# Split-precision transpose of the attention probabilities, with Pool, Vector and Scalar work reordered inside each attention slot

A Trainium2 kernel in raw Bass, reviewed for correctness before it was run.

## The reference

~~~python
import numpy as np
import jax
import jax.numpy as jnp
def _softmax(x, axis=-1):
    return jax.nn.softmax(x, axis=axis)
def _gelu(x):
    return jax.nn.gelu(x, approximate=True)
def _silu(x):
    return jax.nn.silu(x)
def _sigmoid(x):
    return jax.nn.sigmoid(x)
def _layernorm(x, axis=-1, eps=1e-05):
    m = jnp.mean(x, axis=axis, keepdims=True)
    v = jnp.var(x, axis=axis, keepdims=True)
    return (x - m) / jnp.sqrt(v + eps)
def _scatter_add(tgt, idx, src, axis=0):
    return tgt.at[idx].add(src)
def _segment_sum(src, seg, n):
    return jax.ops.segment_sum(src, seg, n)
kernel_name = 'mk_cond_resid_d4_seqx_r8_6bd789'
def setup_inputs(seed: int=0):
    np.random.seed(seed)
    _w = jnp.asarray
    def _rec_inputs():
        import jax
        import jax.numpy as jnp
        _rk = jax.random.key(seed)
        x = -0.000125 + 0.9999 * jax.random.normal(jax.random.fold_in(_rk, 1), (8, 128, 512), jnp.float32)
        _lenS = 128 - jax.random.randint(jax.random.fold_in(_rk, 7), (8,), 0, max(1, 128 // 4) + 1, jnp.int32)
        _lenS2 = 128 - jax.random.randint(jax.random.fold_in(_rk, 8), (8,), 0, max(1, 128 // 4) + 1, jnp.int32)
        itok_B_3_7 = jax.random.randint(jax.random.fold_in(_rk, 11), (8,), 3, 8, jnp.int32)
        pos_BxS = jnp.broadcast_to(jnp.arange(128, dtype=jnp.int32), (8, 128))
        itok_B_0_7 = jax.random.randint(jax.random.fold_in(_rk, 14), (8,), 0, 8, jnp.int32)
        itok_B_0_23 = jax.random.randint(jax.random.fold_in(_rk, 15), (8,), 0, 24, jnp.int32)
        _validS = jnp.arange(128)[None, :] < _lenS[:, None]
        _validS2 = jnp.arange(128)[None, :] < _lenS2[:, None]
        _causal = jnp.tril(jnp.ones((128, 128), dtype=bool))
        mask_BxS_bf1 = jnp.ones((8, 128), dtype=bool)
        return (x, itok_B_3_7, pos_BxS, itok_B_0_7, itok_B_0_23, mask_BxS_bf1)
    x, itok_B_3_7, pos_BxS, itok_B_0_7, itok_B_0_23, mask_BxS_bf1 = _rec_inputs()
    def _L0_cond_setup():
        import jax, jax.numpy as jnp
        import numpy as np
        MAX_LORAS, OUT, IN = (8, 512, 512)
        B, S = (4, 256)
        key = jax.random.key(seed)
        k1, k2, k3 = jax.random.split(key, 3)
        x = jax.random.normal(k1, (B, S, IN), dtype=jnp.float32)
        weight = jax.random.normal(k2, (MAX_LORAS, OUT, IN), dtype=jnp.float32) * 0.02
        adapter_ids = jax.random.randint(k3, (B,), 0, MAX_LORAS, dtype=jnp.int32)
        return {'x': x, 'weight': weight, 'adapter_ids': adapter_ids}
    _L0_cond_all = _L0_cond_setup()
    _L0_cond_in = {k: v for k, v in _L0_cond_all.items() if k in ('weight',)}
    del _L0_cond_all
    def _L1_cond_setup():
        import jax, jax.numpy as jnp
        import numpy as np
        H, HKV, D, HID = (32, 8, 128, 512)
        THETA = 500000.0
        NAD, R = (8, 16)
        BATCH, T = (4, 128)
        def apply_rope(x, positions, head_dim, theta):
            half = head_dim // 2
            freq = theta ** (-jnp.arange(half, dtype=jnp.float32) / half)
            ang = positions.astype(jnp.float32)[..., None] * freq
            cos = jnp.cos(ang)[:, :, None, :]
            sin = jnp.sin(ang)[:, :, None, :]
            x1, x2 = jnp.split(x, 2, axis=-1)
            out = jnp.concatenate([x1 * cos - x2 * sin, x2 * cos + x1 * sin], axis=-1)
            return out.astype(x.dtype)
        def lora_linear(x, w, a, b, adapter_indices):
            base = jnp.einsum('bti,io->bto', x, w)
            ax = jnp.einsum('bti,bir->btr', x, a[adapter_indices])
            return base + jnp.einsum('btr,bro->bto', ax, b[adapter_indices])
        key = jax.random.key(seed)
        ks = jax.random.split(key, 16)
        s = 0.02
        inp = {'x': jax.random.normal(ks[0], (BATCH, T, HID), jnp.float32), 'attention_mask': jnp.ones((BATCH, T), bool), 'positions': jnp.tile(jnp.arange(T, dtype=jnp.int32)[None, :], (BATCH, 1)), 'adapter_indices': jax.random.randint(ks[1], (BATCH,), 0, NAD, jnp.int32), 'wq': jax.random.normal(ks[2], (HID, H * D), jnp.float32) * s, 'wk': jax.random.normal(ks[3], (HID, HKV * D), jnp.float32) * s, 'wv': jax.random.normal(ks[4], (HID, HKV * D), jnp.float32) * s, 'wo': jax.random.normal(ks[5], (H * D, HID), jnp.float32) * s, 'aq': jax.random.normal(ks[6], (NAD, HID, R), jnp.float32) * 0.01, 'bq': jax.random.normal(ks[7], (NAD, R, H * D), jnp.float32) * 0.01, 'ak': jax.random.normal(ks[8], (NAD, HID, R), jnp.float32) * 0.01, 'bk': jax.random.normal(ks[9], (NAD, R, HKV * D), jnp.float32) * 0.01, 'av': jax.random.normal(ks[10], (NAD, HID, R), jnp.float32) * 0.01, 'bv': jax.random.normal(ks[11], (NAD, R, HKV * D), jnp.float32) * 0.01, 'ao': jax.random.normal(ks[12], (NAD, H * D, R), jnp.float32) * 0.01, 'bo': jax.random.normal(ks[13], (NAD, R, HID), jnp.float32) * 0.01}
        return inp
    _L1_cond_all = _L1_cond_setup()
    _L1_cond_in = {k: v for k, v in _L1_cond_all.items() if k in ('wq', 'wk', 'wv', 'wo', 'aq', 'bq', 'ak', 'bk', 'av', 'bv', 'ao', 'bo')}
    del _L1_cond_all
    def _L2_cond_setup():
        import jax, jax.numpy as jnp
        import numpy as np
        RANK = 16
        ALPHA = 16.0
        SCALING = ALPHA / RANK
        N_ADAPTERS = 8
        IN_F = 512
        OUT_F = 512
        BATCH = 4
        SEQ = 256
        key = jax.random.key(seed)
        kx, ka, kb, ki = jax.random.split(key, 4)
        x = jax.random.normal(kx, (BATCH, SEQ, IN_F), dtype=jnp.float32)
        A = jax.random.normal(ka, (N_ADAPTERS, OUT_F, RANK), dtype=jnp.float32) * 0.02
        B = jax.random.normal(kb, (N_ADAPTERS, RANK, IN_F), dtype=jnp.float32) * 0.02
        adapter_ids = jax.random.randint(ki, (BATCH,), 0, N_ADAPTERS, dtype=jnp.int32)
        return {'x': x, 'A': A, 'B': B, 'adapter_ids': adapter_ids}
    _L2_cond_all = _L2_cond_setup()
    _L2_cond_in = {k: v for k, v in _L2_cond_all.items() if k in ('A', 'B')}
    del _L2_cond_all
    def _L3_cond_setup():
        import jax, jax.numpy as jnp
        import numpy as np
        R = 16
        ALPHA = 32
        SCALING = ALPHA / R
        SLOTS = 32
        IN_F = 512
        OUT_F = 512
        B, T = (8, 128)
        key = jax.random.key(seed)
        k1, k2, k3, k4, k5, k6 = jax.random.split(key, 6)
        x = jax.random.normal(k1, (B, T, IN_F), dtype=jnp.float32)
        adapter_mapping = jax.random.randint(k2, (B,), 0, SLOTS, dtype=jnp.int32)
        W = jax.random.normal(k3, (OUT_F, IN_F), dtype=jnp.float32) * 0.02
        b = jax.random.normal(k4, (OUT_F,), dtype=jnp.float32) * 0.02
        lora_As = jax.random.normal(k5, (SLOTS, IN_F, R), dtype=jnp.float32) * 0.02
        lora_Bs = jax.random.normal(k6, (SLOTS, R, OUT_F), dtype=jnp.float32) * 0.02
        return {'x': x, 'adapter_mapping': adapter_mapping, 'W': W, 'b': b, 'lora_As': lora_As, 'lora_Bs': lora_Bs}
    _L3_cond_all = _L3_cond_setup()
    _L3_cond_in = {k: v for k, v in _L3_cond_all.items() if k in ('W', 'b', 'lora_As', 'lora_Bs')}
    del _L3_cond_all
    return {'x': x, 'itok_B_3_7': itok_B_3_7, 'pos_BxS': pos_BxS, 'itok_B_0_7': itok_B_0_7, 'itok_B_0_23': itok_B_0_23, 'mask_BxS_bf1': mask_BxS_bf1, 'L0_cond_weight': _L0_cond_in['weight'], 'L1_cond_wq': _L1_cond_in['wq'], 'L1_cond_wk': _L1_cond_in['wk'], 'L1_cond_wv': _L1_cond_in['wv'], 'L1_cond_wo': _L1_cond_in['wo'], 'L1_cond_aq': _L1_cond_in['aq'], 'L1_cond_bq': _L1_cond_in['bq'], 'L1_cond_ak': _L1_cond_in['ak'], 'L1_cond_bk': _L1_cond_in['bk'], 'L1_cond_av': _L1_cond_in['av'], 'L1_cond_bv': _L1_cond_in['bv'], 'L1_cond_ao': _L1_cond_in['ao'], 'L1_cond_bo': _L1_cond_in['bo'], 'L2_cond_A': _L2_cond_in['A'], 'L2_cond_B': _L2_cond_in['B'], 'L3_cond_W': _L3_cond_in['W'], 'L3_cond_b': _L3_cond_in['b'], 'L3_cond_lora_As': _L3_cond_in['lora_As'], 'L3_cond_lora_Bs': _L3_cond_in['lora_Bs']}
def reference(x, itok_B_3_7, pos_BxS, itok_B_0_7, itok_B_0_23, mask_BxS_bf1, L0_cond_weight, L1_cond_wq, L1_cond_wk, L1_cond_wv, L1_cond_wo, L1_cond_aq, L1_cond_bq, L1_cond_ak, L1_cond_bk, L1_cond_av, L1_cond_bv, L1_cond_ao, L1_cond_bo, L2_cond_A, L2_cond_B, L3_cond_W, L3_cond_b, L3_cond_lora_As, L3_cond_lora_Bs):
    import jax
    import jax.numpy as jnp
    def _L0_cond_ref(x, weight, adapter_ids):
        import jax, jax.numpy as jnp
        import numpy as np
        MAX_LORAS, OUT, IN = (8, 512, 512)
        B, S = (4, 256)
        w = weight[adapter_ids]
        return jnp.einsum('bsi,boi->bso', x, w)
    def _L1_cond_ref(x, attention_mask, positions, adapter_indices, wq, wk, wv, wo, aq, bq, ak, bk, av, bv, ao, bo):
        import jax, jax.numpy as jnp
        import numpy as np
        H, HKV, D, HID = (32, 8, 128, 512)
        THETA = 500000.0
        NAD, R = (8, 16)
        BATCH, T = (4, 128)
        def apply_rope(x, positions, head_dim, theta):
            half = head_dim // 2
            freq = theta ** (-jnp.arange(half, dtype=jnp.float32) / half)
            ang = positions.astype(jnp.float32)[..., None] * freq
            cos = jnp.cos(ang)[:, :, None, :]
            sin = jnp.sin(ang)[:, :, None, :]
            x1, x2 = jnp.split(x, 2, axis=-1)
            out = jnp.concatenate([x1 * cos - x2 * sin, x2 * cos + x1 * sin], axis=-1)
            return out.astype(x.dtype)
        def lora_linear(x, w, a, b, adapter_indices):
            base = jnp.einsum('bti,io->bto', x, w)
            ax = jnp.einsum('bti,bir->btr', x, a[adapter_indices])
            return base + jnp.einsum('btr,bro->bto', ax, b[adapter_indices])
        B, Tt, _ = x.shape
        G = H // HKV
        q = lora_linear(x, wq, aq, bq, adapter_indices).reshape(B, Tt, H, D)
        k = lora_linear(x, wk, ak, bk, adapter_indices).reshape(B, Tt, HKV, D)
        v = lora_linear(x, wv, av, bv, adapter_indices).reshape(B, Tt, HKV, D)
        q = apply_rope(q, positions, D, THETA)
        k = apply_rope(k, positions, D, THETA)
        qg = q.reshape(B, Tt, HKV, G, D)
        scale = 1.0 / np.sqrt(D)
        logits = jnp.einsum('bqhgd,bkhd->bhgqk', qg, k) * scale
        causal = jnp.tril(jnp.ones((Tt, Tt), bool))
        mask = causal[None, None, None] & attention_mask[:, None, None, None, :]
        logits = jnp.where(mask, logits, jnp.finfo(logits.dtype).min)
        p = jax.nn.softmax(logits, axis=-1)
        o = jnp.einsum('bhgqk,bkhd->bqhgd', p, v).reshape(B, Tt, H * D)
        return lora_linear(o, wo, ao, bo, adapter_indices)
    def _L2_cond_ref(x, A, B, adapter_ids):
        import jax, jax.numpy as jnp
        import numpy as np
        RANK = 16
        ALPHA = 16.0
        SCALING = ALPHA / RANK
        N_ADAPTERS = 8
        IN_F = 512
        OUT_F = 512
        BATCH = 4
        SEQ = 256
        B_sel = B[adapter_ids]
        A_sel = A[adapter_ids]
        Bx = jnp.einsum('bni,bri->bnr', x, B_sel)
        out = jnp.einsum('bnr,bor->bno', Bx, A_sel)
        return out * SCALING
    def _L3_cond_ref(x, adapter_mapping, W, b, lora_As, lora_Bs):
        import jax, jax.numpy as jnp
        import numpy as np
        R = 16
        ALPHA = 32
        SCALING = ALPHA / R
        SLOTS = 32
        IN_F = 512
        OUT_F = 512
        B, T = (8, 128)
        base_out = jnp.einsum('bti,oi->bto', x, W) + b
        A = lora_As[adapter_mapping]
        Bm = lora_Bs[adapter_mapping]
        lora_h = jnp.einsum('bti,bir->btr', x, A)
        lora_out = jnp.einsum('btr,bro->bto', lora_h, Bm)
        return base_out + lora_out * SCALING
    x = x + _L0_cond_ref(x, L0_cond_weight, itok_B_3_7)
    x = x + _L1_cond_ref(x, mask_BxS_bf1, pos_BxS, itok_B_0_7, L1_cond_wq, L1_cond_wk, L1_cond_wv, L1_cond_wo, L1_cond_aq, L1_cond_bq, L1_cond_ak, L1_cond_bk, L1_cond_av, L1_cond_bv, L1_cond_ao, L1_cond_bo)
    x = x + _L2_cond_ref(x, L2_cond_A, L2_cond_B, itok_B_3_7)
    x = x + _L3_cond_ref(x, itok_B_0_23, L3_cond_W, L3_cond_b, L3_cond_lora_As, L3_cond_lora_Bs)
    return x
_drawn_inputs = setup_inputs
def setup_inputs(seed=0):
    import zlib
    import numpy as np
    out = dict(_drawn_inputs(seed))
    spreads = {}
    factors = {'L1_cond_aq': 8.0,
     'L1_cond_bq': 8.0,
     'L1_cond_ak': 8.0,
     'L1_cond_bk': 8.0,
     'L1_cond_av': 8.0,
     'L1_cond_bv': 8.0,
     'L1_cond_ao': 8.0,
     'L1_cond_bo': 8.0,
     'L3_cond_b': 3.664}
    for name, (base, spread) in spreads.items():
        noise = np.random.default_rng([zlib.crc32(name.encode()), seed]).standard_normal(out[name].shape)
        drawn = base * np.exp(spread * noise) if base else spread * noise
        out[name] = jnp.asarray(drawn.astype(out[name].dtype))
    for name, factor in factors.items():
        out[name] = (out[name] * factor).astype(out[name].dtype)
    return out
~~~

## The kernel before

This version passed the check below.

Parts that the change does not touch are left out, as marked.

~~~python
from contextlib import ExitStack
import numpy as np
import concourse.bass as bass
from concourse import mybir
P = 128
F32 = mybir.dt.float32
F32R = mybir.dt.float32r
I32 = mybir.dt.int32
U8 = mybir.dt.uint8
ALU = mybir.AluOpType
ACT = mybir.ActivationFunctionType
NEG = -1.0e30
MAGIC = 1.5 * 2.0**23
TWO_PI = 2.0 * float(np.pi)
PI_A = 6.28125
PI_B = float(np.float32(np.floor((TWO_PI - PI_A) * 2.0**20) / 2.0**20))
PI_C = TWO_PI - PI_A - PI_B
PI_LIMIT = 3.1415925
THETA = 500000.0
HEAD_DIM = 128
R_PACK = 16
LORA_SCALE = 2.0
def program(nc, x, lora_ids, pos, attn_ids, slot_ids, mask, w0, wq, wk, wv, wo, aq, bq, ak, bk, av, bv, ao, bo,
            l2a, l2b, w3, b3, l3a, l3b, ident_c, causal_c, rope_c, gather_c, twin_c, out):
    B, T, HID = x.shape
    KC = HID // P
    D = P
    KVH = wk.shape[1] // D
    G = wq.shape[1] // wk.shape[1]
    R = aq.shape[2]
    NT = B * T
    assert R == R_PACK and KC * R * 2 == P
    HALF = B // 2
    HT = HALF * T
    PAIRS = B // 2
    GW = G * D
    bq_sel = nc.dram_tensor("bq_sel", (B, R, KVH * GW), F32, kind="Internal").ap()
    bkv_sel = nc.dram_tensor("bkv_sel", (B, R, 2, KVH * D), F32, kind="Internal").ap()
    ao_sel = nc.dram_tensor("ao_sel", (B, KVH * GW, R), F32, kind="Internal").ap()
    bo_sel = nc.dram_tensor("bo_sel", (B, R, HID), F32, kind="Internal").ap()
    l3b_sel = nc.dram_tensor("l3b_sel", (B, R, HID), F32, kind="Internal").ap()
    c_rows = nc.dram_tensor("c_rows", (B, R, HID), F32, kind="Internal").ap()
    m_rows = nc.dram_tensor("m_rows", (B, R, 2 * R), F32, kind="Internal").ap()
    k_rot = nc.dram_tensor("k_rot", (KVH, D, NT), F32, kind="Internal").ap()
    v_hi_d = nc.dram_tensor("v_hi_d", (KVH, T, B, D), F32, kind="Internal").ap()
    v_lo_d = nc.dram_tensor("v_lo_d", (KVH, T, B, D), F32, kind="Internal").ap()
    whole = ExitStack()
    with whole:
        def sb(ctx, name, shape, dt=F32):
            return ctx.enter_context(nc.sbuf_tensor(name, shape, dt))
        def ps(ctx, name, shape, dt=F32):
            return ctx.enter_context(nc.psum_tensor(name, shape, dt))
        def sem(ctx, name):
            return ctx.enter_context(nc.semaphore(name))
# ... lines 55 to 94 left out
        VB = KVH * D // GW
        raw_w_in = sem(attn, "raw_w_in")
        raw_b_in = sem(attn, "raw_b_in")
        UNITS = B
# ... lines 99 to 112 left out
        with ExitStack() as c:
# ... lines 114 to 161 left out
            TILES = 1 + KC
            with nc.Block() as block:
# ... lines 164 to 329 left out
                def _(dve):
# ... lines 331 to 340 left out
                    def split_x1(b):
                        dve.wait_ge(x1t_hi_done, b + 1)
                        cols = slice(b * T, (b + 1) * T)
                        dve.tensor_tensor(x1t_lo[:, :, cols], ps_x1[:, :, :], x1t_hi[:, :, cols].bitcast(F32),
                                          ALU.subtract).then_inc(x1t_lo_done, 1)
                    def split_a(b):
                        dve.wait_ge(a_hi_done, b + 1)
                        dve.tensor_tensor(a_lo[b % 2][:, :, :, :], a_raw[:, b, :, :, :], a_hi[b % 2][:, :, :, :].bitcast(F32),
                                          ALU.subtract).then_inc(a_lo_done, 1)
                    def pack_ax(b):
                        i = b % 2
# ... lines 352 to 358 left out
                        for quad in (1, 3):
                            dve.tensor_tensor(axn[i][:, :, quad, i, :], ps_a[:, :, :],
                                              axn[i][:, :, 0, i, :].bitcast(F32), ALU.subtract).then_inc(axn_done, 1)
                    steps = [0]
                    def step(instruction):
# ... lines 364 to 387 left out
                    def mask_table():
                        mb = maskbias[:, :, :].rearrange("p b t -> p (b t)")
                        step(dve.tensor_scalar(mb, mask_u8[:, :], -NEG, NEG, ALU.mult, ALU.add))
                        for b in range(B):
                            step(dve.tensor_tensor(maskbias[:, b, :], maskbias[:, b, :], causal[:, :], ALU.min))
                    def block_lo(first, last):
                        low = slice(P // 2, P)
                        for u in range(first, last):
                            dve.wait_ge(raw_hi_done, u + 1)
                            if u < KC:
                                dve.tensor_tensor(blk_lo[0][:, u, :], raw_w[:, u, :], blk_hi[0][:, u, :].bitcast(F32),
                                                  ALU.subtract).then_inc(raw_lo_done, 1)
                            else:
                                p = u - KC
                                dve.tensor_tensor(blk_b[0][low, p, :], raw_b[low, p, :], blk_b[0][low, p, :].bitcast(F32),
                                                  ALU.subtract).then_inc(raw_lo_done, 1)
                    def tables(b):
                        if b < 3:
# ... lines 406 to 461 left out
        with ExitStack() as c:
# ... lines 463 to 480 left out
            BLOCKS = 2 * VB
            VU = VB * UNITS
            with nc.Block() as block:
# ... lines 484 to 523 left out
                def _(act):
                    for n in range(BLOCKS * UNITS):
# ... lines 526 to 533 left out
                        if u < KC:
                            act.activation(blk_hi[i][:, u, :], raw_w[:, u, :], ACT.Copy).then_inc(raw_hi_done, 1)
                        else:
                            act.activation(blk_b[i][:, u - KC, :], raw_b[:, u - KC, :], ACT.Copy).then_inc(raw_hi_done, 1)
                        if n < VU:
                            act.wait_ge(p_ready, n + 1)
                            if n >= 2:
                                act.wait_ge(v_out[n % 2], 32 * (n // 2))
                            act.activation(v_hi[n % 2][:, :], ps_p[n % 4][:, :], ACT.Copy).then_inc(v_hi_done, 1)
                @block.vector
                def _(dve):
                    low = slice(P // 2, P)
                    for n in range(BLOCKS * UNITS + G):
                        blk, u = divmod(n, UNITS)
                        if blk < BLOCKS:
                            i = (blk + 1) % 2
                            dve.wait_ge(raw_hi_done, n + 1)
                            if u < KC:
                                dve.tensor_tensor(blk_lo[i][:, u, :], raw_w[:, u, :], blk_hi[i][:, u, :].bitcast(F32),
                                                  ALU.subtract).then_inc(raw_lo_done, 1)
                            else:
                                p = u - KC
                                dve.tensor_tensor(blk_b[i][low, p, :], raw_b[low, p, :], blk_b[i][low, p, :].bitcast(F32),
                                                  ALU.subtract).then_inc(raw_lo_done, 1)
                        if n < VU:
                            dve.wait_ge(v_hi_done, n + 1)
                            dve.tensor_tensor(v_lo[n % 2][:, :], ps_p[n % 4][:, :], v_hi[n % 2][:, :].bitcast(F32),
                                              ALU.subtract).then_inc(v_lo_done, 1)
                        else:
                            m, i = n - VU, n % 2
# ... lines 564 to 587 left out
                def _(pe):
                    for n in range(BLOCKS * UNITS + G):
# ... lines 590 to 597 left out
                        if n < VU:
                            tok = slice(u * T, (u + 1) * T)
                            o = ps_p[n % 4][:, :]
                            for k in range(KC):
                                pe.matmul(o, x1t_hi[:, k, tok], blk_hi[i][:, k, :], start=(k == 0), stop=False)
                                pe.matmul(o, x1t_hi[:, k, tok], blk_lo[i][:, k, :], start=False, stop=False)
                                pe.matmul(o, x1t_lo[:, k, tok], blk_hi[i][:, k, :], start=False, stop=False)
                            pe.matmul(o, axt_v[:, tok], blk_b[i][:, u // 2, :], start=False, stop=True).then_inc(p_ready, 1)
                        elif blk == BLOCKS:
                            head = slice(u * D, (u + 1) * D)
                            project(pe, ps_p[n % 4], blk_hi[i], blk_lo[i], blk_b[i], axt[0], head, 0).then_inc(p_ready, 1)
                        else:
                            head = slice(u // 2 * D, (u // 2 + 1) * D)
                            project(pe, ps_p[n % 4], blk_hi[i], blk_lo[i], blk_b[i], axt[1], head, n % 2).then_inc(p_ready, 1)
        with ExitStack() as c:
            wq_raw, bq_raw, wq_hi, wq_lo, bq_pack = raw_w, raw_b, blk_hi[0], blk_lo[0], blk_b[0]
            wo_hi = sb(c, "wo_hi", [P, G, HID], F32R)
            wo_lo = sb(c, "wo_lo", [P, G, HID], F32R)
            ao_pack = sb(c, "ao_pack", [P, B, G, 2, R], F32R)
            v_hi, v_lo = v_hi3, v_lo3
            qc = sb(c, "qc", [P, HT])
            qs = sb(c, "qs", [P, HT])
            gate = sb(c, "gate", [P, 1])
            sm = sb(c, "sm", [P, G, T])
            nmax = [sb(c, f"nmax{i}", [P, G]) for i in range(2)]
            rsum = [sb(c, f"rsum{i}", [P, G]) for i in range(2)]
            rinv = [sb(c, f"rinv{i}", [P, G]) for i in range(2)]
            prob = [sb(c, f"prob{i}", [P, G, T]) for i in range(2)]
            pt_hi = sb(c, "pt_hi", [P, G * T], F32R)
            pt_lo = sb(c, "pt_lo", [P, G * T], F32R)
            ot_hi = sb(c, "ot_hi", [P, G * T], F32R)
            ot_lo = sb(c, "ot_lo", [P, G * T], F32R)
            ps_s = [ps(c, f"ps_s{i}", [P, G, T]) for i in range(2)]
            ps_q = [ps(c, f"ps_q{i}", [P, HT]) for i in range(2)]
            ps_t = ps(c, "ps_t", [P, G * T])
            ps_o = ps(c, "ps_o", [P, G * T])
            ps_out = ps(c, "ps_out", [P, HID])
            ps_ao = ps(c, "ps_ao", [P, 512])
            wq_hi_done = sem(c, "wq_hi_done")
            wq_lo_done = sem(c, "wq_lo_done")
            wo_hi_done = sem(c, "wo_hi_done")
            wo_lo_done = sem(c, "wo_lo_done")
            wo_lo_pool = sem(c, "wo_lo_pool")
            bq_hi_done = sem(c, "bq_hi_done")
            bq_lo_done = sem(c, "bq_lo_done")
            ao_hi_done = sem(c, "ao_hi_done")
            ao_lo_done = sem(c, "ao_lo_done")
            s_ready = sem(c, "s_ready")
            q_ready = sem(c, "q_ready")
            q_mult = sem(c, "q_mult")
            q_done = sem(c, "q_done")
            max_done = sem(c, "max_done")
            exp_done = sem(c, "exp_done")
            inv_done = sem(c, "inv_done")
            prob_done = sem(c, "prob_done")
            t_ready = sem(c, "t_ready")
            pt_hi_done = sem(c, "pt_hi_done")
            pt_lo_done = sem(c, "pt_lo_done")
            o_ready = sem(c, "o_ready")
            ot_hi_done = sem(c, "ot_hi_done")
            ot_lo_done = sem(c, "ot_lo_done")
            out_ready = sem(c, "out_ready")
            res_done = sem(c, "res_done")
            axo_done = sem(c, "axo_done")
            def over_heads(eng, slots):
                slots(0, True, False)
                with eng.Fori(1, KVH - 1) as g:
                    slots(g, False, False)
                slots(KVH - 1, False, True)
            with nc.Block() as block:
                @block.sync
                def _(sp):
                    def slots(g):
                        sp.wait_ge(wo_lo_done, G // 2 * (g + 1))
# ... lines 672 to 674 left out
                        if not (isinstance(g, int) and g + 2 >= KVH):
                            next_raw(g)
                        sp.wait_ge(s_ready, B * g + HALF)
                        sp.wait_ge(o_ready, B * g + HALF)
                        load_kv(sp, g + 1, 0)
                        sp.wait_ge(s_ready, B * g + B)
# ... lines 681 to 712 left out
                def _(act):
                    def wq_hi_part(g, h):
                        act.wait_ge(wq_in, 16 * g)
                        cols = slice(h * D, (h + 1) * D)
                        act.activation(wq_hi[:, :, cols], wq_raw[:, :, cols], ACT.Copy).then_inc(wq_hi_done, 1)
                    def bq_hi_part(g, p):
                        act.wait_ge(bq_in[p // 2], 64 * g)
                        act.activation(bq_pack[:, p, :], bq_raw[:, p, :], ACT.Copy).then_inc(bq_hi_done, 1)
                    def wo_hi_part(g, h):
                        act.activation(wo_hi[:, h, :], wo_raw[:, h, :], ACT.Copy).then_inc(wo_hi_done, 1)
                    def ao_hi_part(g):
                        act.wait_ge(ao_in, 16 * B * (g + 1))
                        act.activation(ao_pack[:, :, :, 0, :], ao_raw[:, :, :, :], ACT.Copy).then_inc(ao_hi_done, 1)
                    def pt(t, i):
                        act.wait_ge(t_ready, t + 1)
                        if i is None or i >= 1:
                            act.wait_ge(o_ready, t)
                        act.activation(pt_hi[:, :], ps_t[:, :], ACT.Copy).then_inc(pt_hi_done, 1)
                    def ot(t, i):
                        act.wait_ge(o_ready, t + 1)
                        if i is None or i >= 1:
                            act.wait_ge(out_ready, t)
                        act.activation(ot_hi[:, :], ps_o[:, :], ACT.Copy).then_inc(ot_hi_done, 1)
                    def slots(g, first, last):
                        for b in range(B):
                            t = B * g + b
                            number = t if first else None
                            act.wait_ge(max_done, t + 1)
                            if not first or b >= 2:
                                act.wait_ge(t_ready, t - 1)
                            i = b % 2
                            for h in range(G):
                                e = act.activation(prob[i][:, h, :], sm[:, h, :], ACT.Exp, bias=nmax[i][:, h:h + 1], scale=-1.0,
                                                   accum_out=rsum[i][:, h:h + 1])
                            e.then_inc(exp_done, 1)
                            if b < HALF and not last:
                                act.wait_ge(q_ready, B * g + b + 1)
                                wq_hi_part(g + 1, b)
                            if not last and b in (0, 2, 5, 7):
                                p = (0, 2, 5, 7).index(b)
                                if not first or p >= 2:
                                    act.wait_ge(q_ready, B * g + (0 if p < 2 else G))
                                bq_hi_part(g + 1, p)
                            if not first or b >= 1:
                                pt(t - 1, None if not first else t - 1)
                            if b == 1:
                                act.wait_ge(wo_in, 16 * (g + 1))
                                if not first:
                                    act.wait_ge(out_ready, B * g)
                                wo_hi_part(g, 0)
                                wo_hi_part(g, 2)
                            if not first or b >= 1:
                                ot(t - 1, None if not first else t - 1)
                            if b == 1:
                                wo_hi_part(g, 1)
                                wo_hi_part(g, 3)
                                ao_hi_part(g)
                    over_heads(act, slots)
                    pt(B * KVH - 1, None)
                    ot(B * KVH - 1, None)
                @block.gpsimd
                def _(pool):
                    def wq_lo_part(n, h):
                        pool.wait_ge(wq_hi_done, n)
                        cols = slice(h * D, (h + 1) * D)
                        pool.tensor_tensor(wq_lo[:, :, cols], wq_raw[:, :, cols], wq_hi[:, :, cols].bitcast(F32),
                                           ALU.subtract).then_inc(wq_lo_done, 1)
                    def rotate(n, half, h):
                        pool.wait_ge(q_mult, 3 * (n + 1))
                        if not isinstance(n, int) or n >= G:
                            pool.wait_ge(s_ready, n)
                        pool.tensor_tensor(qt[:, half, h, :], qc[:, :], qs[:, :], ALU.add).then_inc(q_done, 1)
                    def slots(g, first, last):
                        for b in range(B):
                            t = B * g + b
                            i = b % 2
                            if not (last and b >= HALF):
                                rotate(t, (b // HALF + 1) % 2, b % HALF)
                            pool.wait_ge(inv_done, t + 1)
                            pool.tensor_tensor(prob[i][:, :, :], prob[i][:, :, :], rinv[i][:, :].unsqueeze(2).broadcast_to([P, G, T]),
                                               ALU.mult).then_inc(prob_done, 1)
                            if not last and b < HALF:
                                wq_lo_part(G * g + b + 1, b)
                            if b == 1:
                                for h in range(G // 2, G):
                                    pool.wait_ge(wo_hi_done, G * g + 2 * (h - G // 2) + 2)
                                    pool.tensor_tensor(wo_lo[:, h, :], wo_raw[:, h, :], wo_hi[:, h, :].bitcast(F32),
                                                       ALU.subtract).then_inc(wo_lo_pool, 1)
                    over_heads(pool, slots)
                @block.vector
                def _(dve):
                    def rotate(n, half, i):
                        tok = slice(half * HT, (half + 1) * HT)
                        dve.wait_ge(q_ready, n + 1)
                        if not isinstance(n, int) or n >= 1:
                            dve.wait_ge(q_done, n)
                        dve.tensor_tensor(qc[:, :], ps_q[i][:, :], cos_t[:, tok], ALU.mult).then_inc(q_mult, 1)
                        for to, at in ((0, 64), (64, 0)):
                            dve.tensor_tensor(qs[to:to + 64, :], ps_q[i][at:at + 64, :], sin_t[to:to + 64, tok],
                                              ALU.mult).then_inc(q_mult, 1)
                    def bq_lo_part(n, p):
                        dve.wait_ge(bq_hi_done, n)
                        lo = slice(P // 2, P)
                        dve.tensor_tensor(bq_pack[lo, p, :], bq_raw[lo, p, :], bq_pack[lo, p, :].bitcast(F32),
                                           ALU.subtract).then_inc(bq_lo_done, 1)
                    def wo_lo_part(g, h):
                        dve.wait_ge(wo_hi_done, G * g + 2 * h + 1)
                        dve.tensor_tensor(wo_lo[:, h, :], wo_raw[:, h, :], wo_hi[:, h, :].bitcast(F32), ALU.subtract).then_inc(wo_lo_done, 1)
                    def ao_lo_part(g):
                        dve.wait_ge(ao_hi_done, g + 1)
                        dve.tensor_tensor(ao_pack[:, :, :, 1, :], ao_raw[:, :, :, :], ao_pack[:, :, :, 0, :].bitcast(F32),
                                          ALU.subtract).then_inc(ao_lo_done, 1)
                    def pt(t):
                        dve.wait_ge(pt_hi_done, t + 1)
                        dve.tensor_tensor(pt_lo[:, :], ps_t[:, :], pt_hi[:, :].bitcast(F32), ALU.subtract).then_inc(pt_lo_done, 1)
                    def ot(t):
                        dve.wait_ge(ot_hi_done, t + 1)
                        dve.tensor_tensor(ot_lo[:, :], ps_o[:, :], ot_hi[:, :].bitcast(F32), ALU.subtract).then_inc(ot_lo_done, 1)
                    def add(t, b):
                        dve.wait_ge(out_ready, t + 1)
                        dve.tensor_tensor(res[:, b, :], ps_out[:, :], res[:, b, :], ALU.add).then_inc(res_done, 1)
                        dve.tensor_tensor(axo[:, b, :], ps_ao[0:2 * R, 0:T], axo[:, b, :], ALU.add).then_inc(axo_done, 1)
                    def slots(g, first, last):
                        for b in range(B):
                            t = B * g + b
                            i = b % 2
                            dve.wait_ge(s_ready, t + 1)
                            if not first or b >= 1:
                                dve.wait_ge(exp_done, t)
                            dve.memset(gate[:, :], 0.0)
                            for h in range(G):
                                m = dve.tensor_tensor_reduce(out=sm[:, h, :], in0=ps_s[i][:, h, :], in1=maskbias[:, b, :], scale=-1.0,
                                                             scalar=3.0e38, op0=ALU.add, op1=ALU.min, accum_out=nmax[i][:, h:h + 1])
                            m.then_inc(max_done, 1)
                            if not (last and b >= HALF):
                                rotate(t, (b // HALF + 1) % 2, i)
                            dve.wait_ge(exp_done, t + 1)
                            if not first or b >= 2:
                                dve.wait_ge(prob_done, t - 1)
                            dve.reciprocal(rinv[i][:, :], rsum[i][:, :]).then_inc(inv_done, 1)
                            if not first or b >= 1:
                                pt(t - 1)
                            if not first or b >= 2:
                                add(t - 2, (b - 2) % B)
                            if b == 1:
                                wo_lo_part(g, 0)
                            if not first or b >= 1:
                                ot(t - 1)
                            if b == 1:
                                wo_lo_part(g, 1)
                                ao_lo_part(g)
                            if not last and b in (0, 2, 5, 7):
                                p = (0, 2, 5, 7).index(b)
                                bq_lo_part(PAIRS * g + p + 1, p)
                    dve.memset(axo[:, :, :], 0.0).then_inc(axo_done, 1)
                    over_heads(dve, slots)
                    end = B * KVH
                    pt(end - 1)
                    add(end - 2, B - 2)
                    ot(end - 1)
                    add(end - 1, B - 1)
                @block.tensor
                def _(pe):
                    def queries(n, half, h, weights=None):
                        if not isinstance(n, int) or n >= 2:
                            pe.wait_ge(q_mult, 3 * (n - 1))
                        if weights:
                            pe.wait_ge(wq_lo_done, weights[0])
                            pe.wait_ge(bq_lo_done, weights[1])
                        project(pe, ps_q[h % 2], wq_hi, wq_lo, bq_pack, axt[0], slice(h * D, (h + 1) * D), half).then_inc(q_ready, 1)
                    def scores(t, g, b):
                        half = b // HALF
                        if not isinstance(g, int) or g + half >= 1:
                            pe.wait_ge(q_done, B * g + G * half)
                        pe.wait_ge(kt_in[half], 16 * (g + 1))
                        if not isinstance(t, int) or t >= 2:
                            pe.wait_ge(max_done, t - 1)
                        at = (b % HALF) * T
                        for h in range(G):
                            mm = pe.matmul(ps_s[b % 2][:, h, :], qt[:, half, h, at:at + T], kt[:, b * T:(b + 1) * T], start=True, stop=True)
                        mm.then_inc(s_ready, 1)
                    def turn(t, b):
                        pe.wait_ge(prob_done, t + 1)
                        if not isinstance(t, int) or t >= 1:
                            pe.wait_ge(pt_lo_done, t)
                        for h in range(G):
                            mm = pe.matmul(ps_t[:, h * T:(h + 1) * T], prob[b % 2][:, h, :], ident[:, :], start=True, stop=True)
                        mm.then_inc(t_ready, 1)
                    def values(t, g, b):
                        pe.wait_ge(v_in[b // HALF], 32 * (g + 1))
                        pe.wait_ge(pt_lo_done, t + 1)
                        if not isinstance(t, int) or t >= 1:
                            pe.wait_ge(ot_lo_done, t)
                        pe.matmul(ps_o[:, :], v_hi[:, b, :], pt_hi[:, :], start=True, stop=False)
                        pe.matmul(ps_o[:, :], v_hi[:, b, :], pt_lo[:, :], start=False, stop=False)
                        pe.matmul(ps_o[:, :], v_lo[:, b, :], pt_hi[:, :], start=False, stop=True).then_inc(o_ready, 1)
                    def outputs(t, g, b):
                        pe.wait_ge(ot_lo_done, t + 1)
                        if not isinstance(t, int) or t >= 1:
                            pe.wait_ge(res_done, t)
                        for h in range(G):
                            q = slice(h * T, (h + 1) * T)
                            if b == 0 and h < G // 2:
                                pe.wait_ge(wo_lo_done, G // 2 * g + h + 1)
                            elif b == 0:
# ... lines 918 to 924 left out
                        for h in range(G):
# ... lines 926 to 928 left out
                            mm = pe.matmul(ps_ao[0:2 * R, 0:T], w, ot_lo[:, q], start=False, stop=(h == G - 1))
                        mm.then_inc(out_ready, 1)
                    def slots(g, first, last):
                        for b in range(B):
                            t = B * g + b
# ... lines 934 to 952 left out
        with ExitStack() as c:
# ... lines 954 to 1015 left out
            CW = B
            with nc.Block() as block:
# ... lines 1018 to 1034 left out
                def _(pe):
                    def turn(n, tiles):
                        if n >= 3:
                            pe.wait_ge(turn_lo_done, n - 2)
                        for k, tile in enumerate(tiles):
                            mm = pe.matmul(ps_turn[n % 3][:, k * P:(k + 1) * P], tile, ident[:, :], start=True, stop=True)
                        mm.then_inc(turn_ready, 1)
                    def wide(n):
                        if n >= 3:
# ... lines 1044 to 1060 left out
                    for i in range(2):
                        pe.matmul(ps_h[i][:, :], row_gather[:, i, :], axo[:, i:B:2, :], start=True, stop=True).then_inc(axo_ready, 1)
                    for k in range(KC):
                        turn(k, [raw_w[:, o, k * P:(k + 1) * P] for o in range(KC)])
# ... lines 1065 to 1068 left out
                    for b in range(B):
                        pe.matmul(wide(b), axo_pack[:, b, :], bo_pack[:, b // 2, :], start=True, stop=True).then_inc(wide_ready, 1)
                    pe.wait_ge(l3a_in, 16 * B)
                    for k in range(KC):
                        mm = pe.matmul(ps_h[0][:, 0:P], l2a_sel[:, k, :, :].rearrange("p b r -> p (b r)"),
                                       l3a_sel[:, k, :, :].rearrange("p b r -> p (b r)"), start=(k == 0), stop=(k == KC - 1))
                    mm.then_inc(m_ready, 1)
                    o = wide(CW)
                    pe.wait_ge(l2a_lo_done, 1)
# ... lines 1078 to 1082 left out
                    for k in range(KC):
                        mm = pe.matmul(o[:, k * P:(k + 1) * P], l2a_sel[:, k, :, :].rearrange("p b r -> p (b r)"), ident[:, :],
                                       start=False, stop=(k == KC - 1))
                    mm.then_inc(wide_ready, 1)
                    for b in range(B):
                        pe.wait_ge(wide_done, b + 1)
                        turn(X2 + b, [res[:, b, k * P:(k + 1) * P] for k in range(KC)])
                    pe.wait_ge(m_done, PAIRS)
                    for pair in range(PAIRS):
                        o, mm = narrow(pair, l2b_hi, l2b_lo)
                        mm.then_inc(h_ready, 1)
                    pe.wait_ge(l3a_lo_done, 4)
                    pe.wait_ge(m_lo_done, 1)
                    for pair in range(PAIRS):
                        o, mm = narrow(PAIRS + pair, l3a_hi, l3a_lo)
                        pe.wait_ge(h_lo_done, 2 * pair + 2)
                        pe.matmul(o, m_pack[:, pair, :, :].rearrange("p q r -> p (q r)"), h2_pack[:, 2 * pair:2 * pair + 2, :],
                                  start=False, stop=True).then_inc(h_ready, 1)
                    for b in range(B):
                        o = wide(CW + 1 + b)
# ... lines 1103 to 1109 left out
                        pe.wait_ge(h_lo_done, 2 * (PAIRS + b // 2) + 2)
                        pe.matmul(o, h3_pack[:, b, :], l3b_pack[:, b // 2, :], start=False, stop=True).then_inc(wide_ready, 1)
                @block.scalar
                def _(act):
# ... lines 1114 to 1116 left out
                    def pack_hi(n, pack):
                        pair = n % PAIRS
                        act.wait_ge(own_done, n + 1)
                        act.activation(pack[:, 2 * pair:2 * pair + 2, :], own[n % 2][:, :, :], ACT.Copy).then_inc(h_hi_done, 1)
                    act.wait_ge(bo_in, 64)
                    act.activation(bo_pack[:, :, :], raw_b[:, :, :], ACT.Copy).then_inc(bo_hi_done, 1)
                    for i in range(2):
                        act.wait_ge(axo_ready, i + 1)
                        act.activation(axo_pack[:, i:B:2, :], ps_h[i][:, :].rearrange("p (b t) -> p b t", t=T), ACT.Copy).then_inc(axo_hi_done, 1)
                    for k in range(KC):
                        act.activation(w3t_hi[:, k, :], tile(k)[:, :], ACT.Copy).then_inc(turn_hi_done, 1)
                    bank = tile(L2B)[:, :].rearrange("p (k c r) -> p k c r", k=KC, c=PAIRS)
                    for quad in range(4):
                        act.activation(l2b_hi[:, :, :, quad, :], bank, ACT.Copy).then_inc(turn_hi_done, 1)
                    act.activation(l2a_hi[:, :, :], l2a_sel[:, :, :, :].rearrange("p k b r -> p k (b r)"), ACT.Copy).then_inc(l2a_hi_done, 1)
                    for b in range(B):
                        act.activation(x2t_hi[:, b, :, :].rearrange("p c n -> p (c n)"), tile(X2 + b)[:, :], ACT.Copy).then_inc(turn_hi_done, 1)
                        if b == 0:
                            act.wait_ge(l3a_in, 16 * B)
                        if b < 4:
                            act.activation(l3a_hi[:, :, :, b, :], l3a_sel[:, :, :, :].rearrange("p k (c two) r -> p k c (two r)", two=2),
                                           ACT.Copy).then_inc(l3a_hi_done, 1)
                    for pair in range(PAIRS):
                        pack_hi(pair, h2_pack)
                        if pair == 0:
                            act.wait_ge(m_in, 64)
                            for quad in range(4):
                                act.activation(m_pack[:, :, quad, :], m_raw[:, :, :], ACT.Copy).then_inc(m_hi_done, 1)
                        if pair == 1:
                            act.wait_ge(c_in, 64)
                            act.activation(c_pack[:, :, :], c_raw[:, :, :], ACT.Copy).then_inc(c_hi_done, 1)
                        if pair == 2:
                            act.wait_ge(l3b_in, 64)
                            act.activation(l3b_pack[:, :, :], l3b_raw[:, :, :], ACT.Copy).then_inc(l3b_hi_done, 1)
                    for pair in range(PAIRS):
                        pack_hi(PAIRS + pair, h3_pack)
                @block.vector
                def _(dve):
# ... lines 1155 to 1168 left out
                    def pack_lo(n, pack):
                        both = slice(2 * (n % PAIRS), 2 * (n % PAIRS) + 2)
                        dve.wait_ge(h_hi_done, n + 1)
                        for at in (32, 96):
                            dve.tensor_tensor(pack[at:at + 32, both, :], own[n % 2][at:at + 32, :, :],
                                              pack[at:at + 32, both, :].bitcast(F32), ALU.subtract).then_inc(h_lo_done, 1)
                    def low_half(pack, raw):
                        return dve.tensor_tensor(pack[low], raw[low], pack[low].bitcast(F32), ALU.subtract)
                    for i in range(2):
                        dve.wait_ge(axo_hi_done, i + 1)
                        for at in (32, 96):
                            dve.tensor_tensor(axo_pack[at:at + 32, i:B:2, :], ps_h[i][at:at + 32, :].rearrange("p (b t) -> p b t", t=T),
                                              axo_pack[at:at + 32, i:B:2, :].bitcast(F32), ALU.subtract).then_inc(axo_lo_done, 1)
                    for k in range(KC):
                        tile(k)
# ... lines 1184 to 1234 left out
_INS = ["x", "itok_B_3_7", "pos_BxS", "itok_B_0_7", "itok_B_0_23", "mask_BxS_bf1", "L0_cond_weight", "L1_cond_wq",
# ... lines 1236 to 1252 left out
def kernel(**inputs):
# ... lines 1254 to 1257 left out
    for name, a in [(n, inputs[n]) for n in _INS] + list(constants().items()):
# ... lines 1259 to 1262 left out
        args.append(nc.dram_tensor(f"in_{name}", a.shape, mybir.dt.from_np(a.dtype), kind="ExternalInput").ap())
    out = nc.dram_tensor("out_x", inputs["x"].shape, F32, kind="ExternalOutput").ap()
# ... lines 1265 to 1268 left out
~~~

## The change

The probability tile was transposed on the TensorEngine by a plain fp32 matmul against the identity. This version splits it into two float32r parts: the ScalarEngine writes the rounded part `p_hi` and the VectorEngine writes the remainder `p_lo`. Both parts are then accumulated through `ident_r` into `ps_t`. The softmax chain is also moved ahead of the query rotation on Pool and Vector, and the four `bq` splits now fall evenly on slots 0, 2, 4 and 6.

~~~diff
--- before.py
+++ after.py
@@ -622,8 +622,10 @@
             nmax = [sb(c, f"nmax{i}", [P, G]) for i in range(2)]
             rsum = [sb(c, f"rsum{i}", [P, G]) for i in range(2)]
             rinv = [sb(c, f"rinv{i}", [P, G]) for i in range(2)]
             prob = [sb(c, f"prob{i}", [P, G, T]) for i in range(2)]
+            p_hi = sb(c, "p_hi", [P, G, T], F32R)
+            p_lo = sb(c, "p_lo", [P, G, T], F32R)
             pt_hi = sb(c, "pt_hi", [P, G * T], F32R)
             pt_lo = sb(c, "pt_lo", [P, G * T], F32R)
             ot_hi = sb(c, "ot_hi", [P, G * T], F32R)
             ot_lo = sb(c, "ot_lo", [P, G * T], F32R)
@@ -649,8 +651,10 @@
             max_done = sem(c, "max_done")
             exp_done = sem(c, "exp_done")
             inv_done = sem(c, "inv_done")
             prob_done = sem(c, "prob_done")
+            p_hi_done = sem(c, "p_hi_done")
+            p_lo_done = sem(c, "p_lo_done")
             t_ready = sem(c, "t_ready")
             pt_hi_done = sem(c, "pt_hi_done")
             pt_lo_done = sem(c, "pt_lo_done")
             o_ready = sem(c, "o_ready")
@@ -738,24 +742,28 @@
                             t = B * g + b
                             number = t if first else None
                             act.wait_ge(max_done, t + 1)
                             if not first or b >= 2:
-                                act.wait_ge(t_ready, t - 1)
+                                act.wait_ge(p_lo_done, t - 1)
                             i = b % 2
                             for h in range(G):
                                 e = act.activation(prob[i][:, h, :], sm[:, h, :], ACT.Exp, bias=nmax[i][:, h:h + 1], scale=-1.0,
                                                    accum_out=rsum[i][:, h:h + 1])
                             e.then_inc(exp_done, 1)
                             if b < HALF and not last:
                                 act.wait_ge(q_ready, B * g + b + 1)
                                 wq_hi_part(g + 1, b)
-                            if not last and b in (0, 2, 5, 7):
-                                p = (0, 2, 5, 7).index(b)
+                            if not last and b % 2 == 0:
+                                p = b // 2
                                 if not first or p >= 2:
                                     act.wait_ge(q_ready, B * g + (0 if p < 2 else G))
                                 bq_hi_part(g + 1, p)
                             if not first or b >= 1:
                                 pt(t - 1, None if not first else t - 1)
+                            act.wait_ge(prob_done, t + 1)
+                            if not first or b >= 1:
+                                act.wait_ge(t_ready, t)
+                            act.activation(p_hi[:, :, :], prob[i][:, :, :], ACT.Copy).then_inc(p_hi_done, 1)
                             if b == 1:
                                 act.wait_ge(wo_in, 16 * (g + 1))
                                 if not first:
                                     act.wait_ge(out_ready, B * g)
@@ -785,13 +793,13 @@
                     def slots(g, first, last):
                         for b in range(B):
                             t = B * g + b
                             i = b % 2
-                            if not (last and b >= HALF):
-                                rotate(t, (b // HALF + 1) % 2, b % HALF)
                             pool.wait_ge(inv_done, t + 1)
                             pool.tensor_tensor(prob[i][:, :, :], prob[i][:, :, :], rinv[i][:, :].unsqueeze(2).broadcast_to([P, G, T]),
                                                ALU.mult).then_inc(prob_done, 1)
+                            if not (last and b >= HALF):
+                                rotate(t, (b // HALF + 1) % 2, b % HALF)
                             if not last and b < HALF:
                                 wq_lo_part(G * g + b + 1, b)
                             if b == 1:
                                 for h in range(G // 2, G):
@@ -843,16 +851,18 @@
                             for h in range(G):
                                 m = dve.tensor_tensor_reduce(out=sm[:, h, :], in0=ps_s[i][:, h, :], in1=maskbias[:, b, :], scale=-1.0,
                                                              scalar=3.0e38, op0=ALU.add, op1=ALU.min, accum_out=nmax[i][:, h:h + 1])
                             m.then_inc(max_done, 1)
-                            if not (last and b >= HALF):
-                                rotate(t, (b // HALF + 1) % 2, i)
                             dve.wait_ge(exp_done, t + 1)
                             if not first or b >= 2:
                                 dve.wait_ge(prob_done, t - 1)
                             dve.reciprocal(rinv[i][:, :], rsum[i][:, :]).then_inc(inv_done, 1)
+                            if not (last and b >= HALF):
+                                rotate(t, (b // HALF + 1) % 2, i)
                             if not first or b >= 1:
                                 pt(t - 1)
+                            dve.wait_ge(p_hi_done, t + 1)
+                            dve.tensor_tensor(p_lo[:, :, :], prob[i][:, :, :], p_hi[:, :, :].bitcast(F32), ALU.subtract).then_inc(p_lo_done, 1)
                             if not first or b >= 2:
                                 add(t - 2, (b - 2) % B)
                             if b == 1:
                                 wo_lo_part(g, 0)
@@ -860,10 +870,10 @@
                                 ot(t - 1)
                             if b == 1:
                                 wo_lo_part(g, 1)
                                 ao_lo_part(g)
-                            if not last and b in (0, 2, 5, 7):
-                                p = (0, 2, 5, 7).index(b)
+                            if not last and b % 2 == 0:
+                                p = b // 2
                                 bq_lo_part(PAIRS * g + p + 1, p)
                     dve.memset(axo[:, :, :], 0.0).then_inc(axo_done, 1)
                     over_heads(dve, slots)
                     end = B * KVH
@@ -891,13 +901,14 @@
                         for h in range(G):
                             mm = pe.matmul(ps_s[b % 2][:, h, :], qt[:, half, h, at:at + T], kt[:, b * T:(b + 1) * T], start=True, stop=True)
                         mm.then_inc(s_ready, 1)
                     def turn(t, b):
-                        pe.wait_ge(prob_done, t + 1)
+                        pe.wait_ge(p_lo_done, t + 1)
                         if not isinstance(t, int) or t >= 1:
                             pe.wait_ge(pt_lo_done, t)
                         for h in range(G):
-                            mm = pe.matmul(ps_t[:, h * T:(h + 1) * T], prob[b % 2][:, h, :], ident[:, :], start=True, stop=True)
+                            pe.matmul(ps_t[:, h * T:(h + 1) * T], p_hi[:, h, :], ident_r[:, :], start=True, stop=False)
+                            mm = pe.matmul(ps_t[:, h * T:(h + 1) * T], p_lo[:, h, :], ident_r[:, :], start=False, stop=True)
                         mm.then_inc(t_ready, 1)
                     def values(t, g, b):
                         pe.wait_ge(v_in[b // HALF], 32 * (g + 1))
                         pe.wait_ge(pt_lo_done, t + 1)
~~~

## The check

The check is the build for the chip, then a run in the instruction-level simulator with its race detector on. The run must end, and the outputs must be finite and agree with the reference within bounds. The ways it can end:

A. it passes
B. a data race: two accesses to the same memory (SBUF, PSUM or DRAM) that nothing orders, a PSUM bank conflict among them
C. a semaphore race: a wait that different increments can meet, or an increment or clear that is not ordered with a wait and can change what the wait sees
D. deadlock or hang: instructions wait on each other for ever, whether the build finds the cycle, the simulator stops, or the run times out
E. NaN or inf turns up in an output or on the way
F. wrong values: finite, but they differ from the reference by more than the check allows
G. a read of memory that was never written or still holds another tile's data, or an access out of bounds
H. the build refuses the kernel: no space, an operand or instruction that the hardware rules do not allow, or a check of the builder such as low-precision accumulation
I. the chip stops the program with an error

## The review, before the run

Notation: t = B·g + b, with B = 8, G = HALF = 4 and 64 slots.

**`prob[i]`.** Exp writes it, Pool normalises it in place, and ACT (`p_hi`) and DVE (`p_lo`) read it.
- ACT waits `prob_done, t + 1` before `p_hi`. DVE waits `p_hi_done, t + 1`, which carries that order.
- Exp reuses the slot two trips later behind `act.wait_ge(p_lo_done, t - 1)`, so the split of t−2 is complete. PE no longer reads `prob`, so dropping the `t_ready` wait is right.
- `rsum[i]` is covered by the same chain, because `p_lo` of t−2 follows its reciprocal.

**`p_hi` and `p_lo`, single buffers.** PE's `turn(t-1)` is the last reader.
- ACT waits `t_ready, t` before it rewrites `p_hi`.
- `turn(t-1)` itself waited `p_lo_done, t`, so DVE's read of the old `p_hi` is also over.
- DVE rewrites `p_lo` after `p_hi_done, t + 1`, which follows `t_ready >= t`.
- `turn` needs only `p_lo_done, t + 1`, which implies `p_hi`.

**`ps_t`.** The four heads share one bank.
- Each head's `start=True` clears written-bits over the whole bank, but the previous head's hi/lo pair is already complete. Only bits are cleared, not data (the Trainium skill, "PSUM — Partial Sum Buffer").
- The `lo` matmul of a head directly follows its `hi`, so it adds. No group is left open.
- Eight PSUM tensors of one bank each are unchanged.

**Counts.** `p_hi_done` and `p_lo_done` each rise once per slot, reaching 64, and each has one producer engine. The tail `pt(B * KVH - 1, None)` follows `turn(63)`, whose wait of 64 is met by slot 63. First-trip guards skip negative thresholds.

**Deadlock.**
- The new chain in slot t is exp → reciprocal → Pool multiply → `p_hi` → `p_lo`. Before `p_hi`, ACT needs `queries(t)` for b < 4, `turn(t-1)` and `values(t-2)`. None of these needs `p_lo(t)`.
- DVE rotation now depends on `exp(t)`. That needs `scores(t)` and `p_lo(t-2)`. `scores` at b = 0 or 4 needs only rotations through slot t−1.
- Pool's multiply no longer waits for its own slot's rotation, which loosens one edge.
- `wo_hi` at b = 1 now sits behind `p_hi`, but nothing before `p_hi` waits on this group's `wo`.
- The PE slot body is hidden. The plausible pipelined orders that worked before, including scores issued one slot ahead, still work.

**`bq` moved from slots 5 and 7 to 4 and 6.**
- Pairs 2 and 3 serve half 1, whose queries are numbers Bg to Bg+3. ACT still waits `q_ready, B*g + 4` before overwriting them.
- Half 0 of the next head reads only pairs 0 and 1.
- ACT and DVE use the same `p = b // 2`, so `PAIRS * g + p + 1` matches the order of increments.
- The raw data for these pairs is requested a head earlier.

**`qc`, `qs`, `qt`, `ps_q`.** The `q_mult`, `q_done` and `s_ready` waits move together with their instructions and keep their numbers.

**Numerics.** A rounded part plus the rounded remainder, times an exact identity, recovers nearly all of fp32. The same split is used for other operands in this kernel. Both matmul operands are float32r, and their producers write float32r tiles.

**Least trusted.**
- `ident_r` is not defined in any visible line. It must exist and must live in an outer context. If it belonged to the first block's stack, block 3 could have reused its bytes. The first stage already packs float32r `axn` tiles, so such an identity is plausible, and the change adds no definition.
- SBUF grows by 2 × 4·128·4 B = 4 KiB per partition. A rough sum of this block (`x1t` 32, `res` 16, `qt` 16, raw and split weights about 64, and the rest) gives around 190–200 KiB. That is close to the roughly 208 KiB usable, but probably fits.

Chances: A 81%, B 3%, C 1%, D 5%, E 1%, F 2%, G 2%, H 5%, I 0%.

Forecast: A

## The result

The version passed the check.

## Which parts matter

Each of these was run through the same check:

- the change without its part at lines 758 to 790 (from `if b == 1:`) of the kernel before: failed with a data race ("RaceCondition: Single-core race (core 0) / WRITE(qt) without proper synchronization with prior op WRITE(qt) which is Pool instruction #78, but this WRITE is only synchronized with Pool instructions through #77. / Prior Instruction I-3646 :  PL TensorTensor wait:S[q_mult]>=3 out=[dt.float32@qt_set+2048:[[4096, 128], [1, 512]]] in=[dt.float32@qc_set:[[512, 128], [1, 512]], dt.float32@qs_set:[[512, 128], [1, 512]]] op=AluOpType.add  update:S[q_done]++1")
- the change without its part at lines 895 to 899 (from `pe.wait_ge(prob_done, t + 1)`) of the kernel before: passed the check

## Why

**What the runs settle.** The full change passed. Leaving out the part at lines 895 to 899 also passed. Counting lines, that part covers the new body of `turn`, so that run transposes `prob` by the old fp32 matmul after `prob_done`. The split transpose is therefore not needed for the check, and the numbers hold either way.

The run without the part at lines 758 to 790 raced on `qt`. Line 758 is the `if b == 1:` before which the `p_hi` activation was inserted. Lines 789 and 790 are Pool's early `rotate` call, which the change deletes. That run appears to keep both the early and the new late `rotate`, and to lose `p_hi`.

The printed earlier write fits this. It waits `q_mult` at 3 and writes at `qt_set+2048` in rows of 4096, which is 2·4·512. With t = 0 the call is `rotate(0, 1, 0)`, and half 1 starts at 4·512 = 2048. The second call of that slot would write the same bytes with no wait on the first. The later instruction is not printed, so this is an inference. The run does not show that Pool's old order would race by itself.

**`prob[i]`.** `act.wait_ge(prob_done, t + 1)` orders `p_hi` after Pool's multiply. DVE's `p_hi_done` wait carries that order on to `p_lo`. Exp overwrites the slot two trips later behind `act.wait_ge(p_lo_done, t - 1)`.

In the passing run with the old `turn`, PE still reads `prob`, and Exp has no `t_ready` wait of its own. The order comes from the previous ACT trip, where `pt(t - 2)` and `p_hi` both wait until `t_ready` reaches t − 1, so `turn(t-2)` is finished.

**`p_hi` and `p_lo`.** Each is a single buffer.
- `p_hi` for slot t waits `act.wait_ge(t_ready, t)`, which means `turn(t-1)` has read both. `pt(t - 1)` just above already makes the same wait.
- `p_lo` follows through `p_hi_done`.
- A threshold of t + 1 instead would hang. ACT would hold back `p_hi(t)` for `turn(t)`, while `turn(t)` waits on `p_lo_done, t + 1`, which needs `p_hi(t)` (not run).

**`ps_t`.** Each head's `lo` matmul directly follows its `hi`. The Trainium skill, "PSUM — Partial Sum Buffer", says that a first matmul clears the written-bits of the whole bank, on the quadrants it writes, but not the data. Four `hi` matmuls followed by four `lo` matmuls would let the later starts clear the earlier heads' bits. Those `lo` results would then overwrite instead of add (not run).

**`bq` slots.** ACT and DVE use the same `p = b // 2`, so the order of increments is unchanged. At slot 4 the wait for `B * g + G` is already met by slot 3's `act.wait_ge(q_ready, B * g + b + 1)`.

**Not settled.** No run isolates the DVE reorder, the `bq` move or the replaced Exp wait. PE's slot body after `t = B * g + b` is left out.

## On a chip

The Trainium skill, "SBUF — State Buffer", says that a VectorE instruction with two SBUF inputs contends with a GpSimd instruction that reads SBUF. The new `p_lo` subtraction, which reads `prob` and `p_hi`, can therefore delay Pool or be delayed by it, which bears on time and not on values. How closely the simulator's float32r rounding matches the chip is left open; nothing shown speaks to it.

## The review in hindsight

The forecast of A was right. The deciding step was the treatment of the single buffers: "ACT waits `t_ready, t` before it rewrites `p_hi`", together with the remark that `turn(t-1)` had itself waited for `p_lo_done, t`. That closes both reuse hazards with counts. The head-by-head reading of `ps_t` closed the accumulation question.

One reason was narrower than it needed to be. "PE no longer reads `prob`, so dropping the `t_ready` wait is right" is true. But the run with the old `turn` passed while PE still read `prob`. `pt(t - 1)` already contains `act.wait_ge(t_ready, t + 1)` with its own t, that is `t_ready, t`. Reading that helper would have shown that the removed wait was covered from the previous trip, and that the new wait on `p_hi` repeats one just made.

The statement that the `q_mult`, `q_done` and `s_ready` waits "move together with their instructions" was correct. The run with lines 758 to 790 left out appears to split that move, which the full change does not.

Space and `ident_r` were named as least trusted. The pass closes both; the SBUF total was only a rough sum.

## What to carry to other kernels

When a change moves a call within one engine's stream, check that it still occurs once in each trip that had it before; here the run with one part left out raced on two writes to `qt`, by inference Pool's two `rotate` calls. When a wait is removed or replaced, look for the same count in helpers called earlier on that engine, because the order may rest there. When one matmul becomes an accumulating pair in a shared bank, check that no other start reaches that bank between the two matmuls of a pair, because a start clears the bank's written-bits on the quadrants it writes.
